# A change to a kernel

A Trainium2 kernel in raw Bass. Each change is traced through the code before it is run; then its result is given, and at the end why.

## The inputs

From the reference program:

~~~python
kernel_name = 'mk_conv_attn_hybrid_d2_conv_nchw96_f8f633'
~~~

The reference program's inputs, by name, type and shape:

~~~text
x: float32 [8, 96, 64, 64]
L0_conv_ln1_g: float32 [96]
L0_conv_ln1_b: float32 [96]
L0_conv_skip_scale: float32 [96]
L0_conv_ln2_g: float32 [96]
L0_conv_ln2_b: float32 [96]
L0_conv_skip_scale2: float32 [96]
L0_conv_in_proj_w: float32 [384, 96]
L0_conv_conv2d_w: float32 [192, 1, 3, 3]
L0_conv_conv2d_b: float32 [192]
L0_conv_x_proj_w: float32 [4, 38, 192]
L0_conv_dt_projs_w: float32 [4, 192, 6]
L0_conv_dt_projs_b: float32 [4, 192]
L0_conv_A_logs: float32 [768, 16]
L0_conv_Ds: float32 [768]
L0_conv_out_norm_g: float32 [192]
L0_conv_out_norm_b: float32 [192]
L0_conv_out_proj_w: float32 [96, 192]
L0_conv_cab_w1: float32 [32, 96, 3, 3]
L0_conv_cab_b1: float32 [32]
L0_conv_cab_w2: float32 [96, 32, 3, 3]
L0_conv_cab_b2: float32 [96]
L0_conv_ca_w1: float32 [3, 96, 1, 1]
L0_conv_ca_b1: float32 [3]
L0_conv_ca_w2: float32 [96, 3, 1, 1]
L0_conv_ca_b2: float32 [96]
L1_attn_Wqkv: float32 [96, 288]
L1_attn_bqkv: float32 [288]
L1_attn_Wff: float32 [96, 96]
L1_attn_bff: float32 [96]
L1_ffn_W1: float32 [384, 96]
L1_ffn_b1: float32 [384]
L1_ffn_W2: float32 [96, 384]
L1_ffn_b2: float32 [96]
~~~

## The kernel

This version passes the check below. Parts that the changes do not touch are left out, as marked.

~~~python
import concourse.bass as bass
import numpy as np
from concourse import mybir
from contextlib import ExitStack
F32 = mybir.dt.float32
BF16 = mybir.dt.bfloat16
F16 = mybir.dt.float16
F8 = mybir.dt.float8e5
ALU = mybir.AluOpType
ACT = mybir.ActivationFunctionType
AX_X = mybir.AxisListType.X
NB, C, H, W = 8, 96, 64, 64
L = H * W
DI = 2 * C
DA = 128
DR = DI - DA
NS = 16
RANK = 6
XR3 = 3 * (RANK + 2 * NS)
NDIR = 4
GROUPS = 32
HEADS = 6
HD = C // HEADS
HID = 4 * C
MT = HID // 128
SQ3 = 3
EPS = 1e-5
CH = 512
NCH = L // CH
RPC = CH // W
SC = 1024
NSC = L // SC
PAD = W + 2
CRR = 16
CRC = CRR * W
CONVR = H // CRR
SLOTS = 2
CREDIT = 4
RING = 6
CRING = 4
LAG = 4
PRE_AT = 3
Y_AT = 2
LN_EXP_SET = 6
def column_map():
    at, cols = 0, {}
# ... lines 47 to 57 left out
def phase_columns():
    at, cols = 0, {}
    for name, shape in (("w_in", (512,)), ("w_x3", (NDIR, 3, XR3)), ("cab1", (3, C)), ("cab2", (3, C))):
        cols[name] = (at, shape)
        at += int(np.prod(shape))
    return cols, at
def setup_columns():
    at, cols = 0, {}
    for name, shape in (("conv_w", (9,)), ("a_log", (6, NS)), ("ds", (2, NDIR)), ("dt_w", (8, 128)), ("sel", (2, NS)), ("w1_t", (HID,)), ("w2_t", (MT, C))):
        cols[name] = (at, shape)
        at += int(np.prod(shape))
    return cols, at
def build(nc, x, weights, phase_weights, setup_weights, out, gate_dram, gn_dram):
# ... lines 71 to 75 left out
    def put(name, shape, dt):
        size = int(np.prod(shape[1:])) * (4 if dt == F32 else 2 if dt in (BF16, F16) else 1)
        t = nc.alloc_sbuf_tensor_at(name, shape, dt, offset=place[0])
        place[0] += (size + 31) // 32 * 32
        return t
# ... lines 81 to 94 left out
    def at(name, shape, dt, offset):
        return nc.alloc_sbuf_tensor_at(name, shape, dt, offset=base + offset)
    KB16 = L * 4
    B0 = 6 * KB16
    PADB = (PAD * PAD * 4 + 31) // 32 * 32
    B1, B2, C0 = B0 + PADB, B0 + 2 * PADB, B0 + 3 * PADB
    def big(name, slot, parts=128):
        return at(name, [parts, L], F32, slot)
    def col(name, p=128, i=None):
        first, shape = cols[name]
        ap = wt[0:p, first:first + int(np.prod(shape))]
        if len(shape) == 2:
            ap = ap.rearrange("p (a b) -> p a b", a=shape[0])
        if len(shape) == 3:
            ap = ap.rearrange("p (a b c) -> p a b c", a=shape[0], b=shape[1])
        return ap if i is None else ap[:, i:i + 1]
    def phase_col(t, name, p=128):
        first, shape = pcols[name]
        first -= post_col if first >= post_col else x3_col if first >= x3_col else 0
        ap = t[0:p, first:first + int(np.prod(shape))]
        if len(shape) == 2:
            ap = ap.rearrange("p (a b) -> p a b", a=shape[0])
        if len(shape) == 3:
            ap = ap.rearrange("p (a b c) -> p a b c", a=shape[0], b=shape[1])
        return ap
    def scol(t, name, p=128):
        first, shape = scols[name]
        ap = t[0:p, first:first + int(np.prod(shape))]
        return ap.rearrange("p (a b) -> p a b", a=shape[0]) if len(shape) == 2 else ap
# ... lines 124 to 146 left out
    def scan_buf(name, ring=None):
        first = [next(scan_place) for _ in range(ring or 1)][0]
        return at(name, [128, SC] if ring is None else [128, ring, SC], F32, first)
# ... lines 150 to 188 left out
    with ExitStack() as ctx:
        ps2 = [ctx.enter_context(nc.psum_tensor(f"ps{i}", [128, SC], F32)) for i in range(4)]
# ... lines 191 to 196 left out
        scan_init pre_mm dt_abs dt_exp dt_ln dt_relu dt_back dt_low dt_log delta_ready du_ready
        b_mm c_mm decayed c_copied dbu_ready scanned carried weighted summed y_taken
        back_in yr_mm yr_copied on_mean_mm on_centered on_squared on_var_mm on_log on_rsqrt on_unit on_affine
        gated out_mm x1_ready ln2_mean_mm ln2_centered ln2_squared ln2_var_mm ln2_log ln2_rsqrt ln2_unit
# ... lines 201 to 206 left out
        S = {n: ctx.enter_context(nc.semaphore(n)) for n in names}
# ... lines 208 to 210 left out
        def load_x(sp, b, nat_in, tok_in):
            sp.dma_start(x_nat[:, :], xv[bass.ds(b, 1)].rearrange("a c l -> (a c) l")).then_inc(nat_in, 16)
            with sp.Fori(0, GROUPS) as g:
                sp.dma_start(x_tok[:, bass.ds(g, 1), :].rearrange("p a c -> p (a c)"),
                             xt[bass.ds(b * GROUPS + g, 1)].rearrange("a p c -> (a p) c")).then_inc(tok_in, 16)
        with nc.Block() as block:
            @block.sync
            def _(sp):
                sp.dma_start(wt[:, :], weights).then_inc(S["w_loaded"], 16)
                sp.dma_start(setup[:, :], setup_weights).then_inc(S["w_loaded"], 16)
                load_x(sp, 0, S["w_loaded"], S["w_loaded"])
                sp.wait_ge(S["w_loaded"], 48 + 16 * GROUPS)
            @block.scalar
            def _(act):
                act.wait_ge(S["w_loaded"], 48 + 16 * GROUPS)
                nc.scalar.activation(a_neg[:, :, :], scol(setup, "a_log"), ACT.Exp).then_inc(S["setup_act"], 1)
# ... lines 227 to 253 left out
        def ln_exp_tables(act):
            act.add_instruction(mybir.InstLoadActFuncSet(name=nc.get_next_instruction_name(),
                                                         act_func_set_id=LN_EXP_SET, ins=[], outs=[]))
        def sl(j):
            return slice(j * CH, (j + 1) * CH) if isinstance(j, int) else bass.ds(j * CH, CH)
        def rows(j, by=0):
            return slice(j * RPC + by, j * RPC + by + RPC) if isinstance(j, int) else bass.ds(j * RPC + by, RPC)
        def rc(ap):
            return ap.rearrange("p (r w) -> p r w", w=W)
        def staggered(*stages):
            for t in range(NCH + max(lag for lag, _ in stages)):
                for lag, stage in sorted(stages, key=lambda s: -s[0]):
                    if 0 <= t - lag < NCH:
                        stage(t - lag)
        def wait_free(eng, freed, j, slots=1):
            if j >= slots:
                eng.wait_ge(freed, j - slots + 1)
        def ln_sum(pe, j, src, ready, bank, freed, done):
            pe.wait_ge(ready, j + 1)
            wait_free(pe, freed, j)
            pe.matmul(bank[0:C, :], col("ones_c", C), src[0:C, sl(j)], start=True, stop=True).then_inc(done, 1)
        def ln_center(dve, j, src, bank, mean_mm, cen, centered):
            dve.wait_ge(mean_mm, j + 1)
            dve.tensor_tensor(cen[:, sl(j)], src[0:C, sl(j)], bank[0:C, :], ALU.subtract).then_inc(centered, 1)
        def ln_square(act, j, cen, centered, sq, squared):
            act.wait_ge(centered, j + 1)
            act.activation(sq[:, sl(j)], cen[:, sl(j)], ACT.Square).then_inc(squared, 1)
        def ln_root(act, j, bank, var_mm, root, logged, done, p=C):
            act.wait_ge(var_mm, j + 1)
            act.activation(root[:, sl(j)], bank[0:p, :], ACT.Ln, bias=col("eps", p)).then_inc(logged, 1)
            act.wait_ge(logged, j + 1)
            act.activation(root[:, sl(j)], root[:, sl(j)], ACT.Exp, scale=-0.5).then_inc(done, 1)
        def ln_unit(dve, j, cen, root, rooted, unit, done):
            dve.wait_ge(rooted, j + 1)
            dve.tensor_tensor(unit[0:C, sl(j)], cen[:, sl(j)], root[:, sl(j)], ALU.mult).then_inc(done, 1)
# ... lines 289 to 292 left out
                def _(sp):
                    sp.dma_start(w_in_sb[:, :], phase_weights[:, 0:x3_col]).then_inc(S["w_in_in"], 16)
                    sp.wait_ge(S["gn_ready"], NCH)
                    sp.dma_start(gn_dram, gn_t[:, :]).then_inc(S["gn_stored"], 16)
                @block.gpsimd
                def _(pool):
                    for i in range(2):
                        pool.memset(pad[i][:, :, :], 0.0).then_inc(S["pads_zero"], 1)
# ... lines 301 to 309 left out
                    def affine(j):
                        act.wait_ge(S["ln1_unit"], j + 1)
                        act.activation(cen1[:, sl(j)], cen1[:, sl(j)], ACT.Identity, bias=col("ln1", C, 1),
                                       scale=col("ln1", C, 0)).then_inc(S["ln1_ready"], 1)
                    def z_out(j):
                        act.wait_ge(S["za_mm"], j + 1)
                        act.copy(gate_a[:, sl(j)], bank["za"]).then_inc(S["za_out"], 1)
                        act.wait_ge(S["zr_mm"], j + 1)
                        act.copy(gate_r[:, sl(j)], bank["zr"][0:DR, :]).then_inc(S["zr_out"], 1)
# ... lines 319 to 342 left out
                    def normalise(j):
                        four = lambda ap: ap.rearrange("p (g t) -> p g t", g=4)
                        scale = gn_small[:, 4 * j:4 * j + 4].unsqueeze(2).broadcast_to([C, 4, 128])
                        shift = gn_small[:, 32 + 4 * j:36 + 4 * j].unsqueeze(2).broadcast_to([C, 4, 128])
                        dve.wait_ge(S["x_turned"], j + 1)
                        dve.tensor_tensor(four(gn_t[:, sl(j)]), four(bank[f"turn{j % 2}"][0:C, :]), scale, ALU.mult)\
                           .then_inc(S["gn_scaled"], 1)
                        dve.wait_ge(S["gn_scaled"], j + 1)
                        dve.tensor_tensor(four(gn_t[:, sl(j)]), four(gn_t[:, sl(j)]), shift, ALU.add)\
                           .then_inc(S["gn_ready"], 1)
                    def x_out(j):
                        if j == 0:
                            dve.wait_ge(S["pads_zero"], 2)
                        dve.wait_ge(S["xi_mm"], j + 1)
                        dve.tensor_copy(pad[0][:, rows(j, 1), 1:W + 1], rc(bank["xi"])).then_inc(S["xi_out"], 1)
                        dve.wait_ge(S["xr_mm"], j + 1)
                        dve.tensor_copy(pad[1][:, rows(j, 1), 1:W + 1], rc(bank["xr"])).then_inc(S["xr_out"], 1)
# ... lines 360 to 376 left out
                    def turn(j):
                        wait_free(pe, S["gn_scaled"], j, 2)
                        for q in range(4):
                            mm = pe.transpose(bank[f"turn{j % 2}"][0:C, q * 128:(q + 1) * 128], x_tok[:, 4 * j + q, :],
                                              col("ident"))
                        mm.then_inc(S["x_turned"], 1)
                    def in_proj(j):
                        pe.wait_ge(S["ln1_ready"], j + 1)
                        for name, lo, hi_ in (("xi", 0, 128), ("xr", 128, 256), ("za", 256, 384), ("zr", 384, 512)):
                            wait_free(pe, S[name + "_out"], j)
                            pe.matmul(bank[name], w_in[:, lo:hi_], cen1[:, sl(j)], start=True, stop=True)\
                              .then_inc(S[name + "_mm"], 1)
# ... lines 389 to 397 left out
                def _(sp):
                    sp.dma_start(w_x3_sb[:, :], phase_weights[:, x3_col:post_col]).then_inc(S["w_x3_in"], 16)
                    sp.wait_ge(S["gates_ready"], NCH)
                    sp.dma_start(gate_dram[0:DA, :], gate_a[:, :]).then_inc(S["gates_stored"], 16)
                    sp.dma_start(gate_dram[DA:DI, :], gate_r[:, :]).then_inc(S["gates_stored"], 16)
                    sp.wait_ge(S["gates_stored"], 32)
                    sp.wait_ge(S["gn_stored"], 16)
# ... lines 405 to 411 left out
                                mm = pe.matmul(ps[0][s], conv_diag[:, t, :],
                                               pad[0][:, rows(j, t // 3), t % 3:t % 3 + W],
                                               start=(t == 0), stop=(t == 8))
                            mm.then_inc(S["conv_mm"], 1)
                    pe.wait_ge(S["u_ready"], NCH + SLOTS)
                    pe.wait_ge(S["ur_ready"], CONVR)
                    pe.wait_ge(S["w_x3_in"], 16)
                    for k in range(NDIR):
                        with pe.Fori(0, NCH // SLOTS) as pair_of:
                            for s in range(SLOTS):
                                j = pair_of * SLOTS + s
                                by_col = ua[:, :].rearrange("p (h w) -> p w h", w=W)[:, rows(j), :]
                                pe.wait_ge(S["xp_rest"], k * NCH + j + 1)
                                o = ps[2][s][0:XR3, :]
                                pe.matmul(o, phase_col(w_x3_sb, "w_x3")[:, k, 0, :], ua[:, sl(j)], start=True, stop=False)
                                pe.matmul(rc(o), phase_col(w_x3_sb, "w_x3")[:, k, 1, :], by_col, start=False, stop=False)
                                pe.matmul(o, phase_col(w_x3_sb, "w_x3")[:, k, 2, :], ur[:, sl(j)],
                                          start=False, stop=True).then_inc(S["xp_mm"], 1)
                @block.scalar
                def _(act):
                    act.sem_inc(S["u_ready"], SLOTS)
                    with act.Fori(0, NCH // SLOTS) as pair_of:
                        for s in range(SLOTS):
                            j = pair_of * SLOTS + s
                            act.wait_ge(S["conv_mm"], j + 1)
                            act.activation(ua[:, sl(j)], ps[0][s], ACT.Silu, bias=col("conv_b", 128, 0))\
                               .then_inc(S["u_ready"], 1)
                            act.activation(gate_a[:, sl(j)], gate_a[:, sl(j)], ACT.Silu)
                            act.activation(gate_r[:, sl(j)], gate_r[:, sl(j)], ACT.Silu)\
                               .then_inc(S["gates_ready"], 1)
                        act.wait_ge(S["conv_r"], 9 * pair_of + 9)
                        part = bass.ds(pair_of * CRC, CRC)
                        act.activation(ur[0:DR, part], conv_acc[0:DR, part], ACT.Silu,
                                       bias=col("conv_b", 128, 1)[0:DR, :])
                        turned = ur[DR:128, :].rearrange("p (w h) -> p h w", h=H)[:, bass.ds(pair_of * CRR, CRR), :]
                        act.activation(turned, rc(conv_acc[DR:128, part]), ACT.Silu,
                                       bias=col("conv_b", 128, 1)[DR:128, :]).then_inc(S["ur_ready"], 1)
                    act.wait_ge(S["gates_stored"], 32)
                    act.wait_ge(S["gn_stored"], 16)
                    for k in range(NDIR):
                        with act.Fori(0, NCH // SLOTS) as pair_of:
                            for s in range(SLOTS):
                                j = pair_of * SLOTS + s
                                act.wait_ge(S["xp_mm"], k * NCH + j + 1)
                                act.copy(hi[:, sl(j)], ps[2][s][0:XR3, :]).then_inc(S["xp_hi"], 1)
                                act.wait_ge(S["xp_rest"], k * NCH + j + 1 + SLOTS)
                                act.copy(mid[:, sl(j)], rest[:, sl(j)]).then_inc(S["xp_mid"], 1)
                @block.vector
                def _(dve):
                    with dve.Fori(0, CONVR) as j:
                        acc = rc(conv_acc[:, bass.ds(j * CRC, CRC)])
                        for t in range(9):
                            tap = pad[1][:, bass.ds(j * CRR + t // 3, CRR), t % 3:t % 3 + W]
                            weight = col("conv_wr")[:, t:t + 1]
                            if t == 0:
                                dve.tensor_scalar(acc, tap, weight, None, ALU.mult).then_inc(S["conv_r"], 1)
                            else:
                                dve.wait_ge(S["conv_r"], 9 * j + t)
                                dve.scalar_tensor_tensor(acc, tap, weight, acc, ALU.mult, ALU.add)\
                                   .then_inc(S["conv_r"], 1)
                    dve.sem_inc(S["xp_rest"], SLOTS)
                    for k in range(NDIR):
                        with dve.Fori(0, NCH // SLOTS) as pair_of:
                            for s in range(SLOTS):
                                j = pair_of * SLOTS + s
                                dve.wait_ge(S["xp_hi"], k * NCH + j + 1)
                                dve.scalar_tensor_tensor(rest[:, sl(j)], hi[:, sl(j)], col("minus_ab", XR3, 0),
                                                         ps[2][s][0:XR3, :], ALU.mult, ALU.add)\
                                   .then_inc(S["xp_rest"], 1)
                                dve.wait_ge(S["xp_mid"], k * NCH + j + 1)
                                dve.scalar_tensor_tensor(parts[:, k, sl(j)], mid[:, sl(j)], col("minus_ab", XR3, 1),
                                                         rest[:, sl(j)], ALU.mult, ALU.add).then_inc(S["xp_ready"], 1)
        def scan():
            pb, pc, py = ps2[0:2], ps2[2], ps2[3]
            def chunk_at(eng, T, c):
                if isinstance(c, int):
                    return c if T < 3 else NSC - 1 - c
                return eng.snap(c if T < 3 else c * -1 + (NSC - 1))
            def span(first, n):
                return slice(first, first + n) if isinstance(first, int) else bass.ds(first, n)
            def chunk(t, T, at):
                if T % 3 == 1:
                    return t[:, :].rearrange("p (h w) -> p w h", w=W)[:, span(at * (SC // H), SC // H), :]
                return t[:, span(at * SC, SC)]
            def like(t, T):
                return t.rearrange("p (w h) -> p w h", h=H) if T % 3 == 1 else t
            def part_cols(at, k, q):
                return parts[:, k, span(at * SC + q * CH, CH)]
            def each_chunk(body, eng):
                for T in range(6):
                    body(T, 0, (T - 1, NSC - 1) if T > 0 else None, (T, 1))
                    with eng.Fori(1, NSC - 1) as c:
                        body(T, c, (T, c - 1), (T, c + 1))
                    body(T, NSC - 1, (T, NSC - 2), (T + 1, 0) if T < 5 else None)
            with nc.Block() as block:
                @block.tensor
                def _(pe):
                    pe.sem_inc(S["summed"], CREDIT)
                    def spread(T, at, bank, kind, n):
                        for q in range(2):
                            mm = pe.matmul(bank[:, q * CH:(q + 1) * CH], sel[:, T % 3, n, :],
                                           part_cols(at, 2 * (T // 3) + kind, q), start=True, stop=True)
                        return mm
                    def pre_dt(T, at):
                        ways = [(2 * (T // 3) + T % 3,) * 2] if T % 3 < 2 else \
                            [(2 * (T // 3) + h, 4 + 2 * (T // 3) + h) for h in range(2)]
                        for q in range(2):
                            for i, (k, w) in enumerate(ways):
                                for p in range(3):
                                    mm = pe.matmul(pc[:, q * CH:(q + 1) * CH], dt_w[:, p, w, :],
                                                   part_cols(at, k, q), start=(i == 0 and p == 0),
                                                   stop=(i == len(ways) - 1 and p == 2))
                        mm.then_inc(S["pre_mm"], 1)
                    def add_up(g, n):
                        if n == 0:
                            pe.wait_ge(S["y_taken"], g + CREDIT)
                        pe.wait_ge(S["weighted"], g * NS + n + 1 + CREDIT)
                        for q in range(2):
                            mm = pe.matmul(py[:, q * CH:(q + 1) * CH], col("ident"),
                                           state[:, n % RING, q * CH:(q + 1) * CH],
                                           start=(n == 0), stop=(n == NS - 1))
                        mm.then_inc(S["summed"], 1)
                    def steps(T, c, previous, following):
                        g = c + T * NSC
                        at = chunk_at(pe, T, c)
                        for n in range(NS):
                            pe.wait_ge(S["dbu_ready"], g * NS + n - 1 + CREDIT)
                            spread(T, at, pb[n % 2], 0, n).then_inc(S["b_mm"], 1)
                            pe.wait_ge(S["c_copied"], g * NS + n + CREDIT)
                            if n == 0 or n == PRE_AT + 1 and following:
                                pe.wait_ge(S["dt_relu"], g + 1 + (n > 0))
                            spread(T, at, pc, 1, n).then_inc(S["c_mm"], 1)
                            if n >= LAG:
                                add_up(g, n - LAG)
                            elif previous:
                                add_up(g - 1, NS + n - LAG)
                            if n == PRE_AT and following:
                                next_at = chunk_at(pe, *following)
                                pe.wait_ge(S["c_copied"], g * NS + n + 1 + CREDIT)
                                pre_dt(following[0], next_at)
                    pre_dt(0, 0)
                    each_chunk(steps, pe)
                    for n in range(NS - LAG, NS):
                        add_up(6 * NSC - 1, n)
                @block.scalar
                def _(act):
                    ln_exp_tables(act)
                    act.sem_inc(S["c_copied"], CREDIT)
                    act.sem_inc(S["decayed"], CREDIT)
                    def softplus_1(T, g):
                        bias = col("dt_b", 128, T)
                        act.wait_ge(S["pre_mm"], g + 1)
                        act.wait_ge(S["dt_low"], g + CREDIT)
                        act.activation(zexp[:, :], pc[:, :], ACT.Abs, bias=bias).then_inc(S["dt_abs"], 1)
                        act.wait_ge(S["delta_ready"], g + CREDIT)
                        act.activation(relu_v[:, :], pc[:, :], ACT.Relu, bias=bias).then_inc(S["dt_relu"], 1)
                    def softplus_2(g):
                        act.wait_ge(S["dt_abs"], g + 1)
                        act.activation(zexp[:, :], zexp[:, :], ACT.Exp, scale=-1.0).then_inc(S["dt_exp"], 1)
                    def softplus_3(g):
                        act.wait_ge(S["dt_exp"], g + 1)
                        act.activation(log_z[:, :], zexp[:, :], ACT.Ln, bias=col("one")).then_inc(S["dt_ln"], 1)
                    def steps(T, c, previous, following):
                        g = c + T * NSC
                        for n in range(NS):
                            if n == 0:
                                act.wait_ge(S["delta_ready"], g + 1 + CREDIT)
                            act.wait_ge(S["scanned"], g * NS + n - 1 + CREDIT)
                            act.activation(decay[:, n % 2, :], delta[:, :], ACT.Exp,
                                           scale=a_neg[:, T, n:n + 1]).then_inc(S["decayed"], 1)
                            act.wait_ge(S["c_mm"], g * NS + n + 1)
                            act.wait_ge(S["weighted"], g * NS + n + 1 - CRING + CREDIT)
                            act.copy(c_sb[:, n % CRING, :], pc[:, :]).then_inc(S["c_copied"], 1)
                            if following:
                                if n == PRE_AT:
                                    softplus_1(following[0], g + 1)
                                if n == PRE_AT + 1:
                                    softplus_2(g + 1)
                                if n == PRE_AT + 2:
                                    softplus_3(g + 1)
                    softplus_1(0, 0)
                    softplus_2(0)
                    softplus_3(0)
                    each_chunk(steps, act)
                @block.vector
                def _(dve):
                    for q in ("scanned", "carried", "dbu_ready", "y_taken", "delta_ready"):
                        dve.sem_inc(S[q], CREDIT)
                    def u_of(T, at):
                        return chunk(ur if T % 3 == 2 else ua, T, at)
                    def carry_on(T, g, n):
                        last = SC - 1 if T < 3 else 0
                        dve.wait_ge(S["scanned"], g * NS + n + 1 + CREDIT)
                        dve.tensor_copy(carry[:, n:n + 1], state[:, n % RING, last:last + 1])\
                            .then_inc(S["carried"], 1)
                    def log_1(g):
                        dve.wait_ge(S["dt_exp"], g + 1)
                        dve.wait_ge(S["dt_log"], g + CREDIT)
                        dve.tensor_scalar(zback[:, :], zexp[:, :], 1.0, -1.0, ALU.add, ALU.add)\
                            .then_inc(S["dt_back"], 1)
                    def inputs(T, at, g):
                        dve.wait_ge(S["dt_log"], g + 1 + CREDIT)
                        dve.wait_ge(S["decayed"], g * NS + CREDIT)
                        dve.tensor_tensor(delta[:, :], relu_v[:, :], log_z[:, :], ALU.add)\
                           .then_inc(S["delta_ready"], 1)
                        dve.wait_ge(S["delta_ready"], g + 1 + CREDIT)
                        dve.wait_ge(S["dbu_ready"], g * NS + CREDIT)
                        dve.tensor_tensor(like(du[:, :], T), like(delta[:, :], T), u_of(T, at), ALU.mult)\
                           .then_inc(S["du_ready"], 1)
                    def take_y(T, at, g):
                        y = chunk(yr if T % 3 == 2 else ya, T, at)
                        dve.wait_ge(S["summed"], g * NS + NS + CREDIT)
                        dve.wait_ge(S["y_taken"], g + CREDIT)
                        if T in (0, 2):
                            d = d_sum[:, 0:1] if T == 0 else d_sum[:, 1:2]
                            dve.scalar_tensor_tensor(y, u_of(T, at), d, py[:, :], ALU.mult, ALU.add)\
                               .then_inc(S["y_taken"], 1)
                        else:
                            dve.tensor_tensor(y, y, like(py[:, :], T), ALU.add).then_inc(S["y_taken"], 1)
                    def steps(T, c, previous, following):
                        g = c + T * NSC
                        before = (previous[0], chunk_at(dve, *previous)) if previous else None
                        after = (following[0], chunk_at(dve, *following)) if following else None
                        way = slice(None, None, 1 if T < 3 else -1)
                        if isinstance(c, int) and c == 0:
                            dve.wait_ge(S["scanned"], g * NS + CREDIT)
                            dve.memset(carry[:, :], 0.0).then_inc(S["scan_init"], 1)
                            dve.wait_ge(S["scan_init"], T + 1)
                        dve.wait_ge(S["du_ready"], g + 1)
                        for n in range(NS):
                            dve.wait_ge(S["b_mm"], g * NS + n + 1)
                            dve.wait_ge(S["scanned"], g * NS + n - 1 + CREDIT)
                            dve.tensor_tensor(dbu[:, n % 2, :], pb[n % 2][:, :], du[:, :], ALU.mult)\
                               .then_inc(S["dbu_ready"], 1)
                            if n > 0:
                                carry_on(T, g, n - 1)
                            dve.wait_ge(S["decayed"], g * NS + n + 1 + CREDIT)
                            if n >= RING:
                                dve.wait_ge(S["summed"], g * NS + n - RING + 1 + CREDIT)
                            elif n < NS % RING:
                                dve.wait_ge(S["summed"], g * NS + n - NS % RING + 1 + CREDIT)
                            dve.wait_ge(S["carried"], g * NS + n - 1 + CREDIT)
                            dve.wait_ge(S["dbu_ready"], g * NS + n + 1 + CREDIT)
                            dve.tensor_tensor_scan(state[:, n % RING, way], decay[:, n % 2, way], dbu[:, n % 2, way],
                                                   carry[:, n:n + 1], ALU.mult, ALU.add).then_inc(S["scanned"], 1)
                            if n == Y_AT and before:
                                take_y(*before, g - 1)
                            if n == PRE_AT + 2 and after:
                                log_1(g + 1)
                        carry_on(T, g, NS - 1)
                        if after:
                            inputs(*after, g + 1)
                    log_1(0)
                    inputs(0, 0, 0)
                    each_chunk(steps, dve)
                    take_y(5, 0, 6 * NSC - 1)
                @block.gpsimd
                def _(pool):
                    pool.sem_inc(S["weighted"], CREDIT)
                    pool.sem_inc(S["dt_low"], CREDIT)
                    pool.sem_inc(S["dt_log"], CREDIT)
                    def log_2(g):
                        pool.wait_ge(S["dt_back"], g + 1)
                        pool.tensor_tensor(zback[:, :], zexp[:, :], zback[:, :], ALU.subtract)\
                            .then_inc(S["dt_low"], 1)
                    def log_3(g):
                        pool.wait_ge(S["dt_low"], g + 1 + CREDIT)
                        pool.wait_ge(S["dt_ln"], g + 1)
                        pool.tensor_tensor(log_z[:, :], log_z[:, :], zback[:, :], ALU.add)\
                            .then_inc(S["dt_log"], 1)
                    def steps(T, c, previous, following):
                        g = c + T * NSC
                        for n in range(NS):
                            pool.wait_ge(S["carried"], g * NS + n + 1 + CREDIT)
                            pool.wait_ge(S["c_copied"], g * NS + n + 1 + CREDIT)
                            pool.tensor_tensor(state[:, n % RING, :], state[:, n % RING, :], c_sb[:, n % CRING, :],
                                               ALU.mult).then_inc(S["weighted"], 1)
                            if following and n == PRE_AT + 4:
                                log_2(g + 1)
                            if following and n == PRE_AT + 6:
                                log_3(g + 1)
                    log_2(0)
                    log_3(0)
                    each_chunk(steps, pool)
        def post_a(img):
            bank = dict(zip(("yr", "on_mean", "on_var", "out", "ln2_mean", "ln2_var", "cab1_0", "cab1_1"),
                            sum(ps, [])))
            with nc.Block() as block:
                @block.sync
                def _(sp):
                    sp.dma_start(gate_a2[:, :], gate_dram[0:DA, :]).then_inc(S["back_in"], 16)
                    sp.dma_start(gate_r2[:, :], gate_dram[DA:DI, :]).then_inc(S["back_in"], 16)
                    sp.dma_start(gn_2[:, :], gn_dram).then_inc(S["back_in"], 16)
                    sp.dma_start(post_w[:, :], phase_weights[:, post_col:n_pcols]).then_inc(S["post_w_in"], 16)
                    sp.wait_ge(S["x1_ready"], NCH)
                    sp.dma_start(x_nat2[:, :], img(xv)).then_inc(S["x_back"], 16)
                @block.tensor
                def _(pe):
                    first = cols["ident"][0] + DR
                    hi_ = wt[:, first:first + 128]
                    def fold(j):
                        turned = yr[:, :].rearrange("p (w h) -> p h w", h=H)[:, rows(j), :]
                        wait_free(pe, S["yr_copied"], j)
                        pe.matmul(bank["yr"], col("ident"), yr[:, sl(j)], start=True, stop=False)
                        pe.matmul(rc(bank["yr"]), hi_, turned, start=False, stop=True).then_inc(S["yr_mm"], 1)
                    def sum_192(j, a, r, name, ready, freed, done):
                        pe.wait_ge(ready, j + 1)
                        wait_free(pe, freed, j)
                        pe.matmul(bank[name], col("ones_di"), a[:, sl(j)], start=True, stop=False)
                        pe.matmul(bank[name], col("ones_di", DR), r[:, sl(j)],
                                  start=False, stop=True).then_inc(done, 1)
                    def out_proj(j):
                        pe.wait_ge(S["gated"], j + 1)
                        wait_free(pe, S["x1_ready"], j)
                        pe.matmul(bank["out"][0:C, :], col("w_out")[:, 0, :], ya[:, sl(j)], start=True, stop=False)
                        pe.matmul(bank["out"][0:C, :], col("w_out", DR)[:, 1, :], yrc[:, sl(j)],
                                  start=False, stop=True).then_inc(S["out_mm"], 1)
                    staggered((0, fold),
                              (1, lambda j: sum_192(j, ya, yrc, "on_mean", S["yr_copied"], S["on_centered"],
                                                    S["on_mean_mm"])),
                              (2, lambda j: sum_192(j, sqa, sqr, "on_var", S["on_squared"], S["on_log"],
                                                    S["on_var_mm"])),
                              (4, out_proj),
                              (5, lambda j: ln_sum(pe, j, x1, S["x1_ready"], bank["ln2_mean"], S["ln2_centered"],
                                                   S["ln2_mean_mm"])),
                              (6, lambda j: ln_sum(pe, j, sq2, S["ln2_squared"], bank["ln2_var"], S["ln2_log"],
                                                   S["ln2_var_mm"])))
                    pe.wait_ge(S["post_w_in"], 16)
                    pe.wait_ge(S["cpad_zero"], 2)
                    def cab1(j):
                        pe.wait_ge(S["ln2_ready"], min(j + 2, NCH))
                        wait_free(pe, S["sides_out"], j, 2)
                        for t in range(3):
                            mm = pe.matmul(bank[f"cab1_{j % 2}"][0:C, :], phase_col(post_w, "cab1", C)[:, t, :],
                                           cpad[:, rows(j, t), :], start=(t == 0), stop=(t == 2))
                        mm.then_inc(S["cab1_mm"], 1)
                    def cab1_sum(j):
                        pe.wait_ge(S["side_zero"], 2)
                        pe.wait_ge(S["sides_out"], j + 1)
                        wait_free(pe, S["gelu_out"], j, 2)
                        pe.matmul(ps[2][j % 2][0:C, :], col("shifts", C), side[:, sl(j)],
                                  start=True, stop=True).then_inc(S["side_mm"], 1)
                    def cab2(j):
                        pe.wait_ge(S["gelu_out"], min(j + 2, NCH))
                        wait_free(pe, S["cb_out"], j, 2)
                        for t in range(3):
                            mm = pe.matmul(ps[0][j % 2][0:C, :], phase_col(post_w, "cab2", C)[:, t, :],
                                           hs[:, rows(j, t), :], start=(t == 0), stop=(t == 2))
                        mm.then_inc(S["cab2_mm"], 1)
                    staggered((0, cab1), (1, cab1_sum), (3, cab2))
                    pe.wait_ge(S["pooled"], NCH + 1)
                    pe.matmul(ps[1][0][0:SQ3, 0:1], col("ca1", C), small[0:C, 16:17], start=True, stop=True)\
                      .then_inc(S["ca1_mm"], 1)
                    pe.wait_ge(S["ca1_out"], 1)
                    pe.matmul(ps[1][1][0:C, 0:1], col("ca2", SQ3), small[0:SQ3, 17:18], start=True, stop=True)\
                      .then_inc(S["ca2_mm"], 1)
                @block.scalar
                def _(act):
                    ln_exp_tables(act)
                    def yr_copy(j):
                        act.wait_ge(S["yr_mm"], j + 1)
                        act.copy(yrc[:, sl(j)], bank["yr"][0:DR, :]).then_inc(S["yr_copied"], 1)
                    def on_square(j):
                        act.wait_ge(S["on_centered"], j + 1)
                        act.activation(sqa[:, sl(j)], ya[:, sl(j)], ACT.Square)
                        act.activation(sqr[:, sl(j)], yrc[:, sl(j)], ACT.Square).then_inc(S["on_squared"], 1)
                    def on_affine(j):
                        act.wait_ge(S["on_unit"], j + 1)
                        act.activation(ya[:, sl(j)], ya[:, sl(j)], ACT.Identity, bias=col("on")[:, 0, 1:2],
                                       scale=col("on")[:, 0, 0:1])
                        act.activation(yrc[:, sl(j)], yrc[:, sl(j)], ACT.Identity, bias=col("on", DR)[:, 1, 1:2],
                                       scale=col("on", DR)[:, 1, 0:1]).then_inc(S["on_affine"], 1)
                    def ln2_affine(j):
                        act.wait_ge(S["ln2_unit"], j + 1)
                        act.activation(cpad[:, rows(j, 1), :], rc(cen2[:, sl(j)]), ACT.Identity,
                                       bias=col("ln2", C, 1), scale=col("ln2", C, 0)).then_inc(S["ln2_ready"], 1)
                    staggered((0, yr_copy), (1, on_square),
                              (2, lambda j: ln_root(act, j, bank["on_var"], S["on_var_mm"], rs, S["on_log"],
                                                    S["on_rsqrt"], 128)),
                              (3, on_affine),
                              (5, lambda j: ln_square(act, j, cen2, S["ln2_centered"], sq2, S["ln2_squared"])),
                              (6, lambda j: ln_root(act, j, bank["ln2_var"], S["ln2_var_mm"], rs2, S["ln2_log"],
                                                    S["ln2_rsqrt"])),
                              (7, ln2_affine))
                    act.wait_ge(S["hs_zero"], 1)
                    def gelu(j):
                        act.wait_ge(S["side_mm"], j + 1)
                        for i in range(3):
                            dst, src = (slice(1, W), slice(0, W - 1)) if i == 0 else \
                                (slice(0, W), slice(0, W)) if i == 1 else (slice(0, W - 1), slice(1, W))
                            last = act.activation(hs[32 * i:32 * i + 32, rows(j, 1), dst],
                                                  rc(ps[2][j % 2][32 * i:32 * i + 32, :])[:, :, src],
                                                  ACT.Gelu, bias=col("cab1_b")[32 * i:32 * i + 32, :])
                        last.then_inc(S["gelu_out"], 1)
                    def cab2_out(j):
                        act.wait_ge(S["cab2_mm"], j + 1)
                        act.activation(cb[:, sl(j)], ps[0][j % 2][0:C, :], ACT.Identity,
                                       bias=col("cab2_b", C)).then_inc(S["cb_out"], 1)
                    staggered((1, gelu), (3, cab2_out))
                    act.wait_ge(S["ca1_mm"], 1)
                    act.activation(small[0:SQ3, 17:18], ps[1][0][0:SQ3, 0:1], ACT.Relu, bias=col("ca1_b", SQ3),
                                   scale=1.0 / L).then_inc(S["ca1_out"], 1)
                    act.wait_ge(S["ca2_mm"], 1)
                    act.activation(small[0:C, 18:19], ps[1][1][0:C, 0:1], ACT.Sigmoid,
                                   bias=col("ca2_b", C)).then_inc(S["ca_ready"], 1)
                @block.gpsimd
                def _(pool):
                    pool.wait_ge(S["gated"], NCH)
                    pool.memset(cpad[:, 0:1, :], 0.0).then_inc(S["cpad_zero"], 1)
                    pool.memset(cpad[:, H + 1:H + 2, :], 0.0).then_inc(S["cpad_zero"], 1)
                    pool.memset(hs[:, :, :], 0.0).then_inc(S["hs_zero"], 1)
                @block.vector
                def _(dve):
                    def on_center(j):
                        dve.wait_ge(S["on_mean_mm"], j + 1)
                        dve.tensor_tensor(ya[:, sl(j)], ya[:, sl(j)], bank["on_mean"], ALU.subtract)
                        dve.tensor_tensor(yrc[:, sl(j)], yrc[:, sl(j)], bank["on_mean"][0:DR, :], ALU.subtract)\
                           .then_inc(S["on_centered"], 1)
                    def on_unit(j):
                        dve.wait_ge(S["on_rsqrt"], j + 1)
                        dve.tensor_tensor(ya[:, sl(j)], ya[:, sl(j)], rs[:, sl(j)], ALU.mult)
                        dve.tensor_tensor(yrc[:, sl(j)], yrc[:, sl(j)], rs[0:DR, sl(j)], ALU.mult)\
                           .then_inc(S["on_unit"], 1)
                    def gate(j):
                        if j == 0:
                            dve.wait_ge(S["back_in"], 48)
                        dve.wait_ge(S["on_affine"], j + 1)
                        dve.tensor_tensor(ya[:, sl(j)], ya[:, sl(j)], gate_a2[:, sl(j)], ALU.mult)
                        dve.tensor_tensor(yrc[:, sl(j)], yrc[:, sl(j)], gate_r2[:, sl(j)], ALU.mult)\
                           .then_inc(S["gated"], 1)
                    def skip(j):
                        dve.wait_ge(S["out_mm"], j + 1)
                        dve.scalar_tensor_tensor(x1[:, sl(j)], gn_2[:, sl(j)], col("skip", C), bank["out"][0:C, :],
                                                 ALU.mult, ALU.add).then_inc(S["x1_ready"], 1)
                    staggered((1, on_center), (3, on_unit), (3, gate), (4, skip),
                              (5, lambda j: ln_center(dve, j, x1, bank["ln2_mean"], S["ln2_mean_mm"], cen2,
                                                      S["ln2_centered"])),
                              (7, lambda j: ln_unit(dve, j, cen2, rs2, S["ln2_rsqrt"], cen2, S["ln2_unit"])))
                    dve.wait_ge(S["x_back"], 16)
                    with dve.Fori(0, NCH) as j:
                        dve.scalar_tensor_tensor(x1[:, sl(j)], x1[:, sl(j)], col("skip2", C), x_nat2[:, sl(j)],
                                                 ALU.mult, ALU.add).then_inc(S["x1_skipped"], 1)
                    dve.wait_ge(S["ln2_var_mm"], NCH)
                    side_rows = side[:, :].rearrange("p (r w) -> p r w", w=W)
                    dve.memset(side_rows[0:32, :, 0:1], 0.0).then_inc(S["side_zero"], 1)
                    dve.memset(side_rows[64:96, :, W - 1:W], 0.0).then_inc(S["side_zero"], 1)
                    def sides(j):
                        dve.wait_ge(S["cab1_mm"], j + 1)
                        for i in range(3):
                            dst, src = (slice(1, W), slice(0, W - 1)) if i == 0 else \
                                (slice(0, W), slice(0, W)) if i == 1 else (slice(0, W - 1), slice(1, W))
                            last = dve.tensor_copy(rc(side[32 * i:32 * i + 32, sl(j)])[:, :, dst],
                                                   rc(bank[f"cab1_{j % 2}"][32 * i:32 * i + 32, :])[:, :, src])
                        last.then_inc(S["sides_out"], 1)
                    def pool_sum(j):
                        dve.wait_ge(S["cb_out"], j + 1)
                        dve.tensor_reduce(small[0:C, 20 + j:21 + j], cb[:, sl(j)], AX_X, ALU.add)\
                           .then_inc(S["pooled"], 1)
# ... lines 870 to 878 left out
                def _(sp):
                    load_x(sp, sp.snap((b + 1) % NB), S["x_nat_in"], S["x_tok_in"])
                    with sp.Fori(0, 4) as i:
                        sp.wait_ge(S["y_ready"], (i + 1) * 2)
                        sp.dma_start(img(ov)[:, bass.ds(i * 2 * CH, 2 * CH)], x3[:, bass.ds(i * 2 * CH, 2 * CH)])\
                          .then_inc(S["stored"], 16)
                    sp.wait_ge(S["stored"], 64)
                    sp.wait_ge(S["x_nat_in"], 16)
                    sp.wait_ge(S["x_tok_in"], 16 * GROUPS)
# ... lines 888 to 899 left out
                    def kv_sum(j):
                        pe.wait_ge(S["kv_copied"], 2 * j + 2)
                        for t in range(4 * j, 4 * j + 4):
                            mm = pe.matmul(bank["kvt"][0:C, 0:C], kv[:, t, C:2 * C], kv[:, t, 0:C],
                                           start=(t == 0), stop=(t == GROUPS - 1))
                        if j == NCH - 1:
                            mm.then_inc(S["kvt_mm"], 1)
# ... lines 907 to 919 left out
                    def attend(j):
                        wait_free(pe, S["x3_ready"], j)
                        pe.matmul(bank["attn"][0:C, :], f_sb[:, :], tn[:, sl(j)], start=True, stop=True)\
                          .then_inc(S["attn_mm"], 1)
                    def hidden(j):
                        pe.wait_ge(S["q1_ready"], j + 1)
                        for m in range(MT):
                            wait_free(pe, S["h_half"], j * MT + m, MT)
                            pe.matmul(bank[f"h{m}"], w1_q[:, m * 128:(m + 1) * 128], q1[:, j % 2, :],
                                      start=True, stop=True).then_inc(S["h_mm"], 1)
                    def back(j):
                        pe.wait_ge(S["h_quant"], j + 1)
                        wait_free(pe, S["y_half"], j)
                        for m in range(MT):
                            mm = pe.matmul(bank["y"][0:C, :], w2_q[:, m, :], h8[:, j % 2, m, :],
                                           start=(m == 0), stop=(m == MT - 1))
                        mm.then_inc(S["y_mm"], 1)
# ... lines 937 to 945 left out
                    def kv_copy(j):
                        for i in (2 * j, 2 * j + 1):
                            act.wait_ge(S["kv_mm"], i + 1)
                            act.copy(kv[:, 2 * i:2 * i + 2, :],
                                     bank[f"kv{i % 2}"][:, 0:4 * C].rearrange("p (t c) -> p t c", t=2))\
                               .then_inc(S["kv_copied"], 1)
# ... lines 952 to 957 left out
                    def half(j):
                        if j >= 2:
                            act.wait_ge(S["h_biased"], j - 1)
                        for m in range(MT):
                            act.wait_ge(S["h_mm"], j * MT + m + 1)
                            act.copy(h16[:, j % 2, m, :], bank[f"h{m}"]).then_inc(S["h_half"], 1)
                    def quantise(j):
                        act.wait_ge(S["h_biased"], j + 1)
                        if j >= 2:
                            act.wait_ge(S["y_mm"], j - 1)
                        act.activation(h8[:, j % 2, :, :], h16b[:, j % 2, :, :], ACT.Copy, saturate=False)\
                           .then_inc(S["h_quant"], 1)
                    def y_half(j):
                        act.wait_ge(S["y_mm"], j + 1)
                        if j >= 2:
                            act.wait_ge(S["y_biased"], j - 1)
                        act.copy(y16[:, j % 2, :], bank["y"][0:C, :]).then_inc(S["y_half"], 1)
# ... lines 975 to 979 left out
                def _(pool):
                    pool.memset(tn[C:C + 1, :], 1.0).then_inc(S["tn_one"], 1)
                @block.vector
                def _(dve):
                    def weigh(j):
                        if j == 0:
                            dve.wait_ge(S["ca_ready"], 1)
                            dve.wait_ge(S["x1_skipped"], NCH)
                        dve.scalar_tensor_tensor(x1[:, sl(j)], cb[:, sl(j)], small[0:C, 18:19], x1[:, sl(j)],
                                                 ALU.mult, ALU.add).then_inc(S["x2_ready"], 1)
# ... lines 990 to 999 left out
                    def attended(j):
                        dve.wait_ge(S["attn_mm"], j + 1)
                        dve.tensor_tensor(x3[:, sl(j)], x2[:, sl(j)], bank["attn"][0:C, :], ALU.add)\
                           .then_inc(S["x3_ready"], 1)
                    def quantised_input(j):
                        dve.wait_ge(S["t2_rsqrt"], j + 1)
                        if j >= 2:
                            dve.wait_ge(S["h_mm"], (j - 1) * MT)
                        dve.tensor_tensor(q1[:, j % 2, :], cen3[:, sl(j)], rs3[:, sl(j)], ALU.mult,
                                          saturate=False).then_inc(S["q1_ready"], 1)
                    def bias_relu(j):
                        if j >= 2:
                            dve.wait_ge(S["h_quant"], j - 1)
                        for m in range(MT):
                            dve.wait_ge(S["h_half"], j * MT + m + 1)
                            last = dve.tensor_scalar(h16b[:, j % 2, m, :], h16[:, j % 2, m, :], b1_q[:, m:m + 1],
                                                     0.0, ALU.add, ALU.max)
                        last.then_inc(S["h_biased"], 1)
                    def finish(j):
                        dve.wait_ge(S["y_half"], j + 1)
                        dve.tensor_scalar(y16b[:, j % 2, :], y16[:, j % 2, :], b2_q[:, 0:1], None, ALU.add)\
                           .then_inc(S["y_biased"], 1)
                        dve.wait_ge(S["y_biased"], j + 1)
                        dve.tensor_tensor(x3[:, sl(j)], x3[:, sl(j)], y16b[:, j % 2, :], ALU.add)\
                           .then_inc(S["y_ready"], 1)
# ... lines 1025 to 1029 left out
            def img(ap):
                return ap[bass.ds(b, 1)].rearrange("a c l -> (a c) l")
# ... lines 1032 to 1038 left out
                def _(sp):
                    for n in names:
                        sp.sem_clear(S[n])
def pack(inputs):
# ... lines 1043 to 1049 left out
    def put(name, value, p0=0):
        t, (first, shape) = (wt, cols[name]) if name in cols else (wp, pcols[name]) if name in pcols else \
            (ws, scols[name])
        value = _np.asarray(value)
        t[p0:p0 + value.shape[0], first:first + int(_np.prod(shape))] = value.reshape(value.shape[0], -1)
    g = {k[len("L0_conv_"):] if k.startswith("L0_conv_") else k: _np.asarray(v) for k, v in inputs.items()}
    cat = _np.concatenate
    wi = g["in_proj_w"].T
# ... lines 1058 to 1071 left out
    for k in range(NDIR):
        half = slice(DR * (k % 2), DR * (k % 2) + DR)
        T, TR = 3 * (k // 2) + k % 2, 3 * (k // 2) + 2
# ... lines 1075 to 1137 left out
def kernel(**inputs):
# ... lines 1139 to 1142 left out
    nc = _bacc.Bacc("TRN2", target_bir_lowering=False, num_devices=1)
    wt, wp, ws = pack(inputs)
    arrays = {"x": _np.ascontiguousarray(inputs["x"]), "weights": wt, "phase_weights": wp, "setup_weights": ws}
    aps = [nc.dram_tensor(k, a.shape, _mybir.dt.from_np(a.dtype), kind="ExternalInput").ap() for k, a in arrays.items()]
    out = nc.dram_tensor("out", (NB, C, H, W), F32, kind="ExternalOutput").ap()
    gates = nc.dram_tensor("gates", (DI, L), F32, kind="Internal").ap()
    gn = nc.dram_tensor("gn", (C, L), F32, kind="Internal").ap()
# ... lines 1150 to 1153 left out
~~~

## The check

Each version is built for the chip and then run in the instruction-level simulator with its race detector on. The run must end, and the outputs must be finite and agree with the reference within bounds. A version can fail by a data race, a semaphore race, a deadlock, NaN or inf, wrong values, a read of memory that it has not written, or a refusal by the build. The simulator fills memory that was never written with NaN and refuses most reads of bytes that still belong to an earlier tile.

## Change 1, to the kernel above

~~~diff
--- before.py
+++ after.py
@@ -609,11 +609,12 @@
                         dve.wait_ge(S["dt_log"], g + CREDIT)
                         dve.tensor_scalar(zback[:, :], zexp[:, :], 1.0, -1.0, ALU.add, ALU.add)\
                             .then_inc(S["dt_back"], 1)
-                    def inputs(T, at, g):
+                    def next_delta(g):
                         dve.wait_ge(S["dt_log"], g + 1 + CREDIT)
                         dve.wait_ge(S["decayed"], g * NS + CREDIT)
                         dve.tensor_tensor(delta[:, :], relu_v[:, :], log_z[:, :], ALU.add)\
                            .then_inc(S["delta_ready"], 1)
+                    def next_du(T, at, g):
                         dve.wait_ge(S["delta_ready"], g + 1 + CREDIT)
                         dve.wait_ge(S["dbu_ready"], g * NS + CREDIT)
                         dve.tensor_tensor(like(du[:, :], T), like(delta[:, :], T), u_of(T, at), ALU.mult)\
@@ -634,7 +635,7 @@
                         after = (following[0], chunk_at(dve, *following)) if following else None
                         way = slice(None, None, 1 if T < 3 else -1)
                         if isinstance(c, int) and c == 0:
-                            dve.wait_ge(S["scanned"], g * NS + CREDIT)
+                            dve.wait_ge(S["carried"], g * NS + CREDIT)
                             dve.memset(carry[:, :], 0.0).then_inc(S["scan_init"], 1)
                             dve.wait_ge(S["scan_init"], T + 1)
                         dve.wait_ge(S["du_ready"], g + 1)
@@ -645,6 +646,8 @@
                                .then_inc(S["dbu_ready"], 1)
                             if n > 0:
                                 carry_on(T, g, n - 1)
+                            if n == NS - 1 and after:
+                                next_delta(g + 1)
                             dve.wait_ge(S["decayed"], g * NS + n + 1 + CREDIT)
                             if n >= RING:
                                 dve.wait_ge(S["summed"], g * NS + n - RING + 1 + CREDIT)
@@ -660,9 +663,10 @@
                                 log_1(g + 1)
                         carry_on(T, g, NS - 1)
                         if after:
-                            inputs(*after, g + 1)
+                            next_du(*after, g + 1)
                     log_1(0)
-                    inputs(0, 0, 0)
+                    next_delta(0)
+                    next_du(0, 0, 0)
                     each_chunk(steps, dve)
                     take_y(5, 0, 6 * NSC - 1)
                 @block.gpsimd
~~~

### Trace

1. The hunks, in order.
 - Hunk 1 splits `inputs(T, at, g)`. `next_delta(g)` holds the waits on `dt_log` and `decayed` and the `delta` write with `delta_ready`. `next_du(T, at, g)` holds the waits on `delta_ready` and `dbu_ready` and the `du` write with `du_ready`.
 - Hunk 2 makes the wait before the `carry` memset test `carried` instead of `scanned`, with the same value `g * NS + CREDIT`.
 - Hunk 3 calls `next_delta(g + 1)` at n == 15, after `carry_on(T, g, 14)` and before scan 15.
 - Hunk 4 keeps `next_du` after `carry_on(T, g, NS - 1)`, and the prologue calls both parts.

2. Names and operands. `next_delta` uses only `g`, and its caller in `steps` passes `g + 1`, as an integer or a `Fori` expression. `delta`, `relu_v` and `log_z` keep the same full-tile operands on VectorE, so no shape or memory changes. The prologue still runs log_1(0), delta 0, du 0 in the old order. For the last chunk `after` is None and both calls are skipped, so 6·NSC deltas are made, as before.

3. Does the early `delta` overwrite race with its readers? With g = 0 the call is next_delta(1), which waits `decayed` >= 16 + 4 = 20. The counter starts with credit 4 and rises once per decay, so 20 means decays 0..15 of chunk 0 are complete. The other reader is du of chunk 0, and `dve.wait_ge(S["du_ready"], g + 1)` at the head of `steps` covers it. For a middle g = 5 the value is 100, again all 16 decays of chunk 5. Scans do not read `delta`. Both readers are closed by semaphore waits.

4. Can that wait hang now that scan 15 lies behind it? Decay 15 waits `scanned` >= g*16 + 14 + 4, that is scans 0..13. Scan 14 was already issued, and carry_on(14) waits for it. Before decay 15, ACT must finish c_copy 14. That needs c_mm 14 and `weighted` through n = 10. Weighted 10 needs carry 10, issued at n = 11. PE's c_mm 14 follows b_mm 14, which needs dbu through 12, and the c_copy of 13. None needs scan 15. Moreover the next old line, `decayed >= g*NS + 15 + 1 + CREDIT`, has the same value, 20 for g = 0; so that wait already stood before scan 15.

5. Can the `dt_log` wait hang? next_delta(1) needs `dt_log` >= 6: two log_3 completions. log_3(1) sits in Pool at n == 10 of chunk 0, after weighted 10, which step 4 shows is reachable. It needs dt_ln(1) from ACT at n == 5 and dt_low from log_2 at n == 8. log_2 needs dt_back from log_1(1), issued by DVE at n == 5. log_1(1) waits dt_exp(1), made by ACT at n == 4, and `dt_log` >= 5, met by log_3(0). The chain closes before DVE's n = 15.

6. Are the sources complete and held? `dt_log` covers `log_z`. `relu_v` for g+1 is written at ACT n == 3, and the `decayed` wait counts later ACT completions up to n = 15; ScalarE's queue is strict FIFO in the Trainium skill's queue account. The next overwrite is softplus_1(g+2), which waits `delta_ready` >= g + 2 + 4 before Relu; that counts delta g+1. softplus_3 comes after it on ACT. No source is overwritten early.

7. What does the earlier `delta_ready` release? ACT may begin decay 0 of chunk g+1 into slot 0 while scan 15 runs. It waits `scanned` >= (g+1)*16 - 1 + 4, so scan 14, the last reader of slot 0, is done. Scan 15 reads slot 1, and decay 1 waits for scan 15. The c_copy that follows still has its own `c_mm` and `weighted` waits.

8. `du` order: next_du waits `delta_ready` for its own delta, then `dbu_ready` >= (g+1)*16 + 4, all 16 dbu reads of the old `du`. Only scan 15 and carry work now lie between the two, and neither touches `du` or `delta`.

9. The `carry` memset. For T = 0, `carried` >= 4 is met by the credit. For T = 1, g = 4 (L/SC), it is 68: all 64 carry copies done, including column 15. Each copy itself waited for its scan, so scan reads of `carry` are also finished. carry_on(15) is issued before this wait, so no hang. The new test is stronger than the old one, which covered no final copy.

10. Semaphore sources: each touched counter is still raised by one engine, in unchanged order, and the waits are monotone thresholds. No new ambiguity arises.

11. Forecast: a pass. The riskiest access is the `delta` write before scan 15, closed by `dve.wait_ge(S["decayed"], g * NS + CREDIT)` together with the `du_ready` wait.

Verdict before the run: it passes the check (chance of passing: 95 in 100).

### Result

The version passed the check.

## Why change 1 passed

A near version failed with a data race:

~~~text
RaceCondition: Single-core race (core 0)
WRITE(carry_61) without proper synchronization with prior op WRITE(carry_61) which is DVE instruction #397, but this WRITE is only synchronized with DVE instructions through #396.
Prior Instruction I-7640 : DVE TensorCopy wait:S[scanned]>=68 out=[dt.float32@carry_61_set+15:[[16, 128], [1, 1]]] in=[dt.float32@state_92_set+4095:[[6144, 128], [1, 1]]]  update:S[carried]++1
Current Instruction I-7645 : DVE Memset wait:S[scanned]>=68 out=[dt.float32@carry_61_set:[[16, 128], [1, 16]]] mode=Const constant=0  update:S[scan_init]++1
~~~

From that version to this one:

~~~diff
--- before.py
+++ after.py
@@ -636,5 +636,5 @@
                         way = slice(None, None, 1 if T < 3 else -1)
                         if isinstance(c, int) and c == 0:
-                            dve.wait_ge(S["scanned"], g * NS + CREDIT)
+                            dve.wait_ge(S["carried"], g * NS + CREDIT)
                             dve.memset(carry[:, :], 0.0).then_inc(S["scan_init"], 1)
                             dve.wait_ge(S["scan_init"], T + 1)
~~~

The change could most easily have broken at the `carry` memset when T goes from 0 to 1. Column 15 is copied last, by `carry_on(T, g, NS - 1)`, and the memset then overwrites all 16 columns.

In the starting kernel the wait `S["scanned"]` did not cover that copy. The order came indirectly: `inputs` issued the `delta` write after the copy, and the `du` write waited for that delta's `delta_ready`. The change moves the delta ahead of scan 15, so that cover is gone. `next_du` then waits only for instructions issued before the copy.

The near version kept the `scanned` wait. Its message names exactly this pair: copy #397 to `carry_61_set+15`, and a memset with `scanned>=68`, synchronized only through #396. The copy itself also waits for `scanned>=68`, so the value counts the scan before it, never the copy.

The passing version waits on `S["carried"]` for 4*16 + 4 = 68, which is 64 copies plus the credit, column 15 included. The deciding rule, which the message shows for this pair, is that a DVE write needs a wait or an explicit drain reaching the completion of the prior write to the same bytes, even when that write is on DVE too.

The trace in hindsight. The forecast was right. Step 9 decided it: `carried` at 68 counts all 64 copies, column 15 included, while the old wait covered no final copy. It does not say what had ordered that copy in the starting kernel: the delta issued after it and the `delta_ready` wait of `du`. Step 5 misplaces two calls: with `PRE_AT = 3`, `log_2` runs in Pool at n == 7 and `log_3` at n == 9, after weighted 9, not at n == 8 and n == 10; its conclusion stands, since both still come before n = 15. Step 6 leans on ScalarE's queue being FIFO for the completion of `relu_v`, which the page states only as queue order. The code does not need it: PE waits for `dt_relu` before c_mm 4 of the chunk, ACT's c_copy 4 waits for that c_mm, and decays 5 to 15 are issued after it. The chip was not run. The pass also settles, for the simulator, the hang questions of steps 4 and 5.

To carry over. When an instruction is moved ahead of another on the same engine, check whether a wait on its semaphore also ordered the one it passed; if so, a later overwrite needs another wait reaching the completion of the passed instruction, or an explicit drain; a wait on that instruction's own semaphore serves, as for the `carry` memset here.
